# A change to a kernel

A Trainium2 kernel in raw Bass. Each change is traced through the code before it is run; then its result is given, and at the end why.

## The inputs

From the reference program:

~~~python
kernel_name = 'mk_adaln_d1_jaxref_r8_70cb84'
~~~

The reference program's inputs, by name, type and shape:

~~~text
L0_attn_hidden_states: float32 [16, 512, 128]
L0_attn_Wq: float32 [128, 128]
L0_attn_Wk: float32 [128, 128]
L0_attn_Wv: float32 [128, 128]
L0_attn_Wb: float32 [128, 8]
L0_attn_conv_q_w: float32 [128, 4]
L0_attn_conv_k_w: float32 [128, 4]
L0_attn_conv_v_w: float32 [128, 4]
L0_attn_fir_short_w: float32 [8, 16, 3]
L0_attn_fir_long_w: float32 [8, 16, 31]
L0_attn_floor_W: float32 [128, 8]
L0_attn_floor_b: float32 [8]
L0_attn_fus_W1: float32 [128, 256]
L0_attn_fus_b1: float32 [256]
L0_attn_fus_W2: float32 [256, 32]
L0_attn_fus_b2: float32 [32]
L0_attn_norm_pf_w: float32 [16]
L0_attn_norm_o_w: float32 [16]
L0_attn_Wo: float32 [128, 128]
L0_ffn_router_w1: float32 [128, 128]
L0_ffn_router_w2: float32 [128, 16]
L0_ffn_w1: float32 [16, 128, 256]
L0_ffn_w2: float32 [16, 128, 256]
L0_ffn_w3: float32 [16, 256, 128]
L0_c: float32 [16, 128]
L0_wmod: float32 [128, 768]
~~~

## The kernel

This version passes the check below. Parts that the changes do not touch are left out, as marked.

~~~python
from contextlib import ExitStack
import concourse.bass as bass
from concourse import mybir
FP = mybir.dt.float32
U32 = mybir.dt.uint32
ALU = mybir.AluOpType
ACT = mybir.ActivationFunctionType
AXX = mybir.AxisListType.X
P = 128
NB, S, D = 16, 512, 128
NH, DH = 8, 16
C = 32
NCH = S // C
NJ = S // P
TAPS, FIR_S, FIR_L = 4, 3, 31
NF = 256
NG = 4
E, DFF, CAP, RH = 16, 256, 32, 128
NQ, G2 = 4, 2
NI = NB * G2
# ... lines 21 to 30 left out
def steps(eng, n, body, first=2):
# ... lines 32 to 36 left out
def skewed(eng, n, parts):
# ... lines 38 to 42 left out
    first, last = (3 - low) // 2 * 2, (n - top) // 2 * 2
# ... lines 44 to 50 left out
def after(eng, sem, t, ago, per=1, at=None, alone=False):
# ... lines 52 to 56 left out
def landed(eng, sems, t, u, dmas=1):
    eng.wait_ge(sems[u], (t - u + 2) * 8 * dmas)
class Ctx:
    def __init__(self, nc, stack):
        self.nc, self.stack = nc, stack
    def sb(self, name, shape, dt=FP):
        return self.stack.enter_context(self.nc.sbuf_tensor(name, shape, dt))
    def ps(self, name):
        return self.stack.enter_context(self.nc.psum_tensor(name, [P, 512], FP))
    def sem(self, name):
        return self.stack.enter_context(self.nc.semaphore(name))
def stage_setup(nc, g, a):
    DRAWN = 3 + 3 * NQ + NB // 2 - 1
    with ExitStack() as stack:
# ... lines 71 to 84 left out
        w_in, c_ready = k.sem("w_in"), k.sem("c_ready")
        cleared, drawn, c_turned = k.sem("cleared"), k.sem("drawn"), k.sem("c_turned")
        mod_ready, dve_done = k.sem("mod_ready"), k.sem("dve_done0")
        gate_ready, row_ready, rows_moved = k.sem("gate_ready"), k.sem("row_ready"), k.sem("rows_moved")
        act_done, full_ready = k.sem("act_done"), k.sem("full_ready")
# ... lines 90 to 95 left out
        def _(sp):
            sp.dma_start(c_in[:, :], a.c).then_inc(c_ready, 16)
            sp.dma_start(wmod[:, :], a.wmod).then_inc(c_ready, 16)
            for dst, src in weights[::2]:
# ... lines 100 to 113 stand in the diff
        def _(act):
            for dst, src in weights[1::2]:
                act.dma_start(dst, src, allow_slow_non_contiguous=True).then_inc(w_in, 16)
# ... lines 117 to 119 left out
            act.activation(gates_row[:, :, :], ps_row[0:NB, 0:2 * D].rearrange("b (k d) -> b k d", k=2),
                           ACT.Copy).then_inc(act_done, 1)
# ... lines 122 to 168 left out
        def _(dve):
# ... lines 170 to 200 left out
            heads = pairs(g.head_ones[:, 0:P:DH])
# ... lines 202 to 211 left out
FIRST = -10
D_K, D_Q, D_KT, D_W, D_KG, D_T, D_A = 3, 6, 6, 5, 5, 4, 4
def need(eng, sem, n, per=1):
    if n >= 0:
        eng.wait_ge(sem, (n + 1) * per)
def unit(n):
    return n if 0 <= n < NCH else None
def stage_front(nc, g, a):
    with ExitStack() as stack:
        k = Ctx(nc, stack)
        W = NB * C
        x_in = [k.sb(f"f_x_in{u}", [P, 4, D]) for u in range(3)]
        st, mv = k.sb("f_st", [P, 4, 6]), k.sb("f_mv", [P, 4, 2])
        dev, rstd, shift = k.sb("f_dev", [P, 4]), k.sb("f_rstd", [P, 4]), k.sb("f_shift", [P, 4])
# ... lines 226 to 229 left out
        v_pad = [k.sb(f"f_v_pad{u}", [P, NB, FIR_S - 1 + C]) for u in range(2)]
# ... lines 231 to 233 left out
        v_tok = [k.sb(f"f_v_tok{u}", [P, W]) for u in range(2)]
        short, s_tok = k.sb("f_short", [P, W]), [k.sb(f"f_s_tok{u}", [P, W]) for u in range(2)]
        sm_tok = [k.sb(f"f_sm_tok{u}", [P, NB, 32]) for u in range(2)]
# ... lines 237 to 253 stand in the diff
        names = """ln_step ln_var ln_root ln_inv ln_ready xh_ready x_ps h_ready halo_ready
                   k_ps v_ps q_ps f0_ps f1_ps sm_ps silu_k silu_v silu_q square_k square_q gelu_0 gelu_1
# ... lines 256 to 262 stand in the diff
        own = [*s.values(), *xs_in, *v_out, *s_out, *sm_out, *o_out]
# ... lines 264 to 270 stand in the diff
                if n is not None:
                    bank[kind, n] = len(count) % 2
# ... lines 273 to 285 left out
        def _(sp):
# ... lines 287 to 289 left out
                             .rearrange("b p d -> p b d")).then_inc(xs_in[n % 3], 16)
            def store(dst, t, src, sems):
# ... lines 292 to 302 stand in the diff
                    need(sp, s["o_copied"], i)
                    store(a.o_tok, i, o_tok[i % 2][:, :], o_out)
                m = unit(i + 4)
                if m is not None:
                    need(sp, s["sm_halved"], m)
                    store(a.logits, m, sm_half[m % 2][:, :, :].rearrange("p b r -> p (b r)"), sm_out)
# ... lines 309 to 317 stand in the diff
            done = 0
# ... lines 319 to 323 left out
            for i in range(FIRST, NCH):
                t, n = unit(i + 5), unit(i + 9)
                if t is not None:
                    need(pool, s["short_done"], t - 2)
                    if t == 0:
                        pool.memset(v_pad[0][:, :, 0:FIR_S - 1], 0.0).then_inc(s["v_halo"], 1)
# ... lines 330 to 348 left out
                if t is not None:
# ... lines 350 to 355 left out
                    pool.tensor_tensor(gamma[:, :, :], bn[:, :, :], inv[:, :, :], ALU.mult).then_inc(s["gamma_ready"], 1)
        @block.scalar
        def _(act):
            def take_valid(out, wide):
                for n in range(G2):
                    last = act.activation(by_seq(out[:, :])[:, :, n * DH:(n + 1) * DH],
# ... lines 362 to 367 stand in the diff
                    need(act, s["nk_inv"], t - 1)
                    act.activation(root[:, :, :], sm_tok[t % 2][:, :, 12:14], ACT.Sqrt, bias=g.eps_l2[:, :]).then_inc(s["nk_root"], 1)
                n = unit(i + 9)
                if n is not None:
                    need(act, s["ln_var"], n)
                    need(act, s["ln_ready"], n - 1)
                    act.activation(dev[:, :], mv[:, :, 1], ACT.Sqrt, bias=g.eps_ln[:, :]).then_inc(s["ln_root"], 1)
                if t is not None:
                    need(act, s["gamma_ready"], t - 1)
                    act.activation(beta[:, :, :], sm_tok[t % 2][:, :, 10:12], ACT.Tanh, scale=0.5).then_inc(s["beta_ready"], 1)
                    if t >= 2:
                        act.wait_ge(sm_out[t % 2], 16 * (t // 2))
                    act.activation(sm_half[t % 2][:, :, :], sm_tok[t % 2][:, :, 0:16], ACT.Copy).then_inc(s["sm_halved"], 1)
# ... lines 381 to 538 left out
        def _(dve):
# ... lines 540 to 552 left out
            by_head = lambda x: x[:, :].rearrange("p (n d) -> p n d", d=DH)
            wide = lambda x: x[:, :, :].rearrange("p b g -> p (b g)").unsqueeze(2).broadcast_to([P, NI, DH])
            for i in range(FIRST, NCH):
                d, t3, t4, t, n, n1 = unit(i), unit(i + 3), unit(i + 4), unit(i + 5), unit(i + 9), unit(i + 10)
# ... lines 557 to 564 left out
                    dve.tensor_tensor(r[:, :], ps_r[:, :], w_tok[d % D_W][:, :], ALU.subtract).then_inc(s["r_ready"], 1)
# ... lines 566 to 569 left out
                if n is not None:
                    need(dve, s["ln_root"], n)
                    need(dve, s["xh_ready"], n - 1)
                    dve.reciprocal(rstd[:, :], dev[:, :]).then_inc(s["ln_inv"], 1)
                    need(dve, s["ln_inv"], n)
                    dve.scalar_tensor_tensor(shift[:, :], mv[:, :, 0], -1.0, rstd[:, :], ALU.mult, ALU.mult).then_inc(s["ln_ready"], 1)
                if t3 is not None:
                    need(dve, s["gl_ps"], t3)
                    need(dve, s["TT_ready"], t3 - 4)
                    dve.transpose(L[t3 // 2 % 2][:, t3 % 2, :, :], ps_a[:, :].rearrange("p (n i) -> p i n", i=C)).then_inc(s["L_taken"], 1)
                    need(dve, s["ga_ps"], t3)
                    need(dve, s["o_ps"], t3 - D_A)
                    dve.tensor_tensor(attn[t3 % D_A][:, :, :], ps_b[:, :].rearrange("p (n i) -> p n i", i=C),
                                      g.causal[:, :].unsqueeze(1).broadcast_to([P, NI, C]), ALU.mult).then_inc(s["attn_ready"], 1)
                part(0, 4)
                if d is not None:
                    need(dve, s["u_ps"], d)
                    need(dve, s["s_ps"], d - 1)
                    need(dve, s["u_copied"], d - 1)
                    dve.transpose(u_wide[:, :], ps_a[:, :]).then_inc(s["u_ready"], 1)
# ... lines 590 to 598 stand in the diff
                    dve.transpose(kg_cm[t4 % D_KG][:, :], kg_tok[:, :]).then_inc(s["kg_ready"], 1)
                part(4, 9)
                if t is not None:
                    need(dve, s["silu_k"], t)
# ... lines 603 to 612 stand in the diff
                    dve.transpose(o_wide[:, :], ps_b[:, :]).then_inc(s["o_turned"], 1)
# ... lines 614 to 619 stand in the diff
                    dve.scalar_tensor_tensor(y, v_pad[t % 2][:, :, 1:1 + C], g.w_short[:, 1:2], y, ALU.mult, ALU.add).then_inc(s["short_step"], 1)
                    need(dve, s["short_step"], 2 * t + 1)
                    dve.scalar_tensor_tensor(y, v_pad[t % 2][:, :, 2:2 + C], g.w_short[:, 2:3], y, ALU.mult, ALU.add).then_inc(s["short_done"], 1)
                    need(dve, s["short_done"], t)
                    if t >= 2:
                        dve.wait_ge(s_out[t % 2], 16 * (t // 2))
                    dve.transpose(s_tok[t % 2][:, :], short[:, :]).then_inc(s["s_turned"], 1)
# ... lines 627 to 644 left out
                if i % 2 == 1:
                    for m in (i + 1, i + 2):
# ... lines 647 to 653 stand in the diff
def stage_back(nc, g, a):
# ... lines 655 to 670 stand in the diff
        normed, nT = k.sb("b_normed", [P, W]), [k.sb(f"b_nT{u}", [P, W]) for u in range(2)]
        x1, xh = ([k.sb(f"b_{n}{u}", [P, 4, D]) for u in range(2)] for n in ("x1", "xh"))
        st, mv = k.sb("b_st", [P, 4, 6]), k.sb("b_mv", [P, 4, 2])
        rstd, shift = k.sb("b_rstd", [P, 4]), k.sb("b_shift", [P, 4])
        hT, rh, lg = [k.sb(f"b_hT{u}", [P, W]) for u in range(2)], k.sb("b_rh", [P, W]), [k.sb(f"b_lg{u}", [E, W]) for u in range(2)]
# ... lines 676 to 687 stand in the diff
        quad = lambda q: slice(32 * q, 32 * q + 32)
        heads = lambda x: x[:, :].rearrange("p (n d) -> p n d", d=DH)
# ... lines 690 to 702 stand in the diff
                sp.dma_start(o_in[t % 3][:, :], a.o_tok[t]).then_inc(so_in[t % 3], 16)
# ... lines 704 to 716 stand in the diff
            for i in range(LAST):
                t = unit(i - 1)
                if unit(i + 3) is not None:
                    load_unit(i + 3)
                if t is not None:
                    need(sp, s["x1_ready"], t)
                    for b in range(4):
                        sp.dma_start(a.rows(a.out, t, b), x1[t % 2][quad(b), :, :]).then_inc(x1_out[t % 2], 16)
                    need(sp, s["xh_ready"], t)
                    for b in range(4):
                        sp.dma_start(a.rows(a.xh2, t, b), xh[t % 2][quad(b), :, :]).then_inc(xh_out[t % 2], 16)
                t = unit(i - 3)
                if t is not None:
# ... lines 730 to 735 stand in the diff
        @block.gpsimd
        def _(pool):
            done = 0
            def inverse_root(out, src, eps, sem):
                nonlocal done
                done += 1
                pool.tensor_scalar(out, src, eps, None, ALU.add).then_inc(s["eps_added"], 1)
                pool.wait_ge(s["eps_added"], done)
                pool.tensor_tensor(out, out, minus_half[:, :], ALU.pow).then_inc(sem, 1)
            pool.memset(minus_half[:, :], -0.5).then_inc(s["exponent"], 1)
            pool.wait_ge(s["exponent"], 1)
            for i in range(LAST):
                m = unit(i - 1)
                if m is not None:
                    need(pool, s["var_ready"], m)
                    need(pool, s["xh_ready"], m - 1)
                    inverse_root(rstd[:, :], mv[:, :, 1], LN_EPS, s["rstd_ready"])
# ... lines 753 to 773 stand in the diff
                    need(act, s["o_ps"], m)
# ... lines 775 to 777 left out
                    act.activation(x1[m % 2][:, :, :].rearrange("p b d -> p (b d)"), ps_o[m % 2][:, :], ACT.Copy).then_inc(s["x1_ready"], 1)
                if l is not None:
# ... lines 780 to 782 left out
                    act.activation(lg[l % 2][:, :], ps_r2[0:E, :], ACT.Copy).then_inc(s["lg_ready"], 1)
                if t is not None:
                    need(act, s["acc_ready"], t)
                    need(act, s["sums_ready"], t - 1)
                    act.activation(sq[:, :], acc[t % 2][:, :], ACT.Square).then_inc(s["sq_ready"], 1)
                    need(act, s["sums_ready"], t)
                    need(act, s["normed_ready"], t - 1)
                    act.activation(factor[:, :], sums[:, :], ACT.Sqrt, bias=g.eps_rms[:, :]).then_inc(s["factor_root"], 1)
                if m is not None:
# ... lines 792 to 794 left out
                        act.wait_ge(xh_out[m % 2], 64 * (m // 2))
# ... lines 796 to 852 stand in the diff
                    need(pe, s["rh_ready"], n - 1)
# ... lines 854 to 861 stand in the diff
                    pe.matmul(ps_o[t % 2][:, :], g.ident[:, :], x_in[t % 3][:, :], start=True, stop=False, skip_group_check=True).then_inc(s["x_ps"], 1)
        @block.vector
        def _(dve):
            done = 0
            def then(*ins):
                nonlocal done
                done += len(ins)
                for x in ins:
# ... lines 870 to 879 stand in the diff
                                       g.floor_b[:, :].unsqueeze(1).broadcast_to([P, 4 * NB, G2]), ALU.add))
                then(dve.tensor_tensor(top[:, :], z[:, :, 0], z[:, :, 1], ALU.max))
                then(dve.tensor_tensor(top[:, :], top[:, :], z[:, :, 2], ALU.max))
# ... lines 883 to 889 stand in the diff
                then(dve.tensor_tensor(top[:, :], z[:, :, 0], z[:, :, 1], ALU.add),
                     dve.tensor_scalar(z[:, :, 3], z[:, :, 3], 0.5, 0.5, ALU.mult, ALU.add),
                     dve.tensor_scalar(zf[:, :], zf[:, :], -0.5 * CMAX, 1.0 - 0.5 * CMAX, ALU.mult, ALU.add))
                then(dve.tensor_tensor(top[:, :], top[:, :], z[:, :, 2], ALU.add),
                     dve.tensor_tensor(z[:, :, 3], z[:, :, 3], zf[:, :], ALU.mult))
                then(dve.reciprocal(top[:, :], top[:, :]),
                     dve.tensor_scalar(zf[:, :], z[:, :, 3], -1.0, 1.0, ALU.mult, ALU.add))
                then(dve.tensor_tensor(top[:, :], top[:, :], zf[:, :], ALU.mult))
                then(dve.tensor_tensor(z[:, :, 0:3], z[:, :, 0:3], top[:, :].unsqueeze(2).broadcast_to([P, 4 * NI, 3]), ALU.mult))
                dve.tensor_tensor(z[:, :, 2], z[:, :, 2], nq[:, :], ALU.mult).then_inc(s["gates_ready"], 1)
            def gate_long(j, f):
                need(dve, s["y_ps"], 4 * j + f)
# ... lines 902 to 927 stand in the diff
                    need(dve, s["t_ps"], n)
                    need(dve, s["r1_ps"], n - 2)
                    dve.tensor_tensor(seqs(hT[n % 2]), seqs(ps_t), g.mod[:, CB, :].unsqueeze(2).broadcast_to([P, NB, C]), ALU.mult).then_inc(s["hT_ready"], 1)
                if t is not None:
                    need(dve, s["prod_step"], 3 * t + 1)
                    dve.tensor_tensor(acc[t % 2][:, :], acc[t % 2][:, :], by_v[:, :], ALU.add).then_inc(s["add_step"], 1)
# ... lines 934 to 939 stand in the diff
                    for c in range(4):
                        dve.bn_stats(st[:, c, :], x1[m % 2][:, c, :]).then_inc(s["st_ready"], 1)
                    need(dve, s["st_ready"], 4 * m + 3)
                    need(dve, s["rstd_ready"], m - 1)
                    need(dve, s["shift_ready"], m - 1)
                    for c in range(4):
# ... lines 946 to 965 stand in the diff
                    dve.scalar_tensor_tensor(heads(normed), heads(acc[t % 2]), DH ** 0.5, factor[:, :].unsqueeze(2).broadcast_to([P, NI, DH]),
                                             ALU.mult, ALU.mult).then_inc(s["normed_ready"], 1)
# ... lines 968 to 975 stand in the diff
        lg = k.sb("route_lg", [P, 2, S])
# ... lines 977 to 985 left out
        loaded, step, neg_ready, exp_ready = k.sem("route_in"), k.sem("route_step"), k.sem("neg_ready"), k.sem("exp_ready")
# ... lines 987 to 1034 left out
def stage_experts(nc, g, a):
    with ExitStack() as stack:
# ... lines 1037 to 1039 left out
        AHEAD = 4
# ... lines 1041 to 1053 left out
        w_in, got_in = [k.sem(f"expert_in{u}") for u in range(3)], [k.sem(f"got_in{u}") for u in range(AHEAD)]
# ... lines 1055 to 1066 left out
        def _(pool):
# ... lines 1068 to 1073 left out
            def add(t):
# ... lines 1075 to 1126 left out
        def _(dve):
# ... lines 1128 to 1136 left out
            for t in range(E):
# ... lines 1138 to 1140 left out
                for m in range(2):
                    last = dve.tensor_tensor(gu[:, m, :], act_g[:, m, :], ps_v[m][:, :], ALU.mult)
# ... lines 1143 to 1147 left out
                for n in range(NGR):
                    last = dve.scalar_tensor_tensor(y[t % 2][:, n * D:(n + 1) * D], ps_y[:, n * D:(n + 1) * D],
# ... lines 1150 to 1154 left out
def adaln_block_kernel(nc, L0_attn_hidden_states, L0_attn_Wq, L0_attn_Wk, L0_attn_Wv, L0_attn_Wb, L0_attn_conv_q_w,
# ... lines 1156 to 1162 left out
    def dram(name, shape):
        return nc.dram_tensor(name, shape, FP).ap()
    a.v_tok, a.s_tok, a.o_tok = (dram(n + "_tok_dram", [NCH, P, NB * C]) for n in "vso")
    a.logits = dram("logits_dram", [NCH, P, NB * 16])
    a.gate_rows = dram("gate_rows_dram", [2, NB, D])
# ... lines 1168 to 1170 left out
    a.windows = [bass.AP(a.band.tensor, 2 * C + q * C * BAND, [[1, C], [BAND, C], [1, 2 * C]]) for q in range(NQ)]
# ... lines 1172 to 1174 left out
    with ExitStack() as stack:
        k = Ctx(nc, stack)
        g.constants = k.sem("constants")
        g.ident, g.head_ones = k.sb("ident", [P, P]), k.sb("head_ones", [P, P])
        g.causal, g.pair_mask = k.sb("causal", [P, C]), k.sb("pair_mask", [P, C])
# ... lines 1180 to 1186 stand in the diff
        g.w_short, g.w_long = k.sb("w_short", [P, FIR_S]), k.sb("w_long", [P, FIR_L])
        g.fus_b1, g.fus_b2, g.floor_b = k.sb("fus_b1", [P, 2]), k.sb("fus_b2", [P, G2 * NG]), k.sb("floor_b", [P, G2])
        g.w_norm, g.pf_sq = k.sb("w_norm", [P, 3]), k.sb("pf_sq", [P, DH])
# ... lines 1190 to 1195 stand in the diff
            (g.fus_W1[:, :], L0_attn_fus_W1), (g.Wo[:, :], L0_attn_Wo),
            (g.rw1[:, :], L0_ffn_router_w1), (g.rw2[:, :], L0_ffn_router_w2),
# ... lines 1198 to 1201 left out
            (g.floor_b[:, :], bass.AP(L0_attn_floor_b.tensor, 0, [[2, NQ], [0, C], [1, 2]])),
            (g.pf_sq[:, :], row(L0_attn_norm_pf_w).broadcast_to([P, DH])),
# ... lines 1204 to 1209 stand in the diff
_INS = ['L0_attn_hidden_states', 'L0_attn_Wq', 'L0_attn_Wk', 'L0_attn_Wv', 'L0_attn_Wb', 'L0_attn_conv_q_w',
        'L0_attn_conv_k_w', 'L0_attn_conv_v_w', 'L0_attn_fir_short_w', 'L0_attn_fir_long_w', 'L0_attn_floor_W',
# ... lines 1212 to 1215 left out
def kernel(**inputs):
# ... lines 1217 to 1222 left out
    for name in _INS:
        x = _np.ascontiguousarray(inputs[name])
        arrays[f"in_{name}_dram"] = x
        args.append(nc.dram_tensor(f"in_{name}_dram", x.shape, _mybir.dt.from_np(x.dtype), kind="ExternalInput").ap())
    for i, (shape, dtype) in enumerate(_OUTS):
        dt = _mybir.dt.from_np(_np.dtype(dtype))
        args.append(nc.dram_tensor(f"out_{i}_dram", shape, dt, kind="ExternalOutput").ap())
# ... lines 1230 to 1233 left out
~~~

## The check

Each version is built for the chip and then run in the instruction-level simulator with its race detector on. The run must end, and the outputs must be finite and agree with the reference within bounds. A version can fail by a data race, a semaphore race, a deadlock, NaN or inf, wrong values, a read of memory that it has not written, or a refusal by the build. The simulator fills memory that was never written with NaN and refuses most reads of bytes that still belong to an earlier tile. The race detector takes semaphore waits and drains, with what follows from them, as order. Queue order serves between TensorE's matmuls and transposes, except in the row-tile case below; on another engine it does not order a compute instruction's write after an earlier compute instruction's read, whatever the distance. It also counts as data races, when nothing orders them, two engines on one PSUM bank and 32-partition quadrant, reads included; two matmuls from different row tiles of one tiling mode into one bank and quadrant; and two Pool instructions in which different Q7 cores both read or both write the same 16 partitions, the cores being counted from each operand's start partition. A wait on an engine's compute instruction covers its earlier compute instructions. Most reads of SBUF or PSUM bytes last written under another tensor's name are refused, padding included.

## Change 1, to the kernel above

~~~diff
--- before.py
+++ after.py
@@ -100,14 +100,9 @@
                 sp.dma_start(dst, src, allow_slow_non_contiguous=True).then_inc(w_in, 16)
             sp.wait_ge(act_done, GATE_ROWS_DONE)
             sp.dma_start(a.gate_rows.rearrange("k b d -> b k d"), gates_row[:, :, :]).then_inc(rows_moved, 16)
-            sp.wait_ge(rows_moved, 16)
-            for bp in range(4):
-                sp.dma_start(g.gb_rows[32 * bp:32 * bp + 32, :, :, :],
-                             a.gate_rows[1].rearrange("(t h e) d -> h t e d", t=2, h=4)[bp:bp + 1]
-                             .broadcast_to([32, 2, 2, D])).then_inc(rows_moved, 16)
             sp.wait_ge(band_ready, 2)
             sp.dma_start(a.band, band[:, :]).then_inc(band_out, 16)
-            sp.wait_ge(rows_moved, 16 * 5)
+            sp.wait_ge(rows_moved, 16)
             sp.wait_ge(band_out, 16)
             sp.wait_ge(w_in, 16 * len(weights))
         @block.scalar
@@ -237,17 +232,19 @@
         sm_half = [k.sb(f"f_sm_half{u}", [P, NB, 16]) for u in range(2)]
         root, inv = k.sb("f_root", [P, NB, G2]), k.sb("f_inv", [P, NB, G2])
         beta, bn, gamma = k.sb("f_beta", [P, NB, G2]), k.sb("f_bn", [P, NB, G2]), k.sb("f_gamma", [P, NB, G2])
-        kg_tok, kg_cm = k.sb("f_kg_tok", [P, W]), [k.sb(f"f_kg_cm{u}", [P, W]) for u in range(D_KG)]
+        kg_tok, kg_cm = short, [k.sb(f"f_kg_cm{u}", [P, W]) for u in range(D_KG)]
         w_tok = [k.sb(f"f_w_tok{u}", [P, W]) for u in range(D_W)]
         heads_k, heads_q = k.sb("f_heads_k", [P, NB, G2, C]), k.sb("f_heads_q", [P, NB, G2, C])
         L = [k.sb(f"f_L{u}", [P, 2, C, C]) for u in range(2)]
         prod = k.sb("f_prod", [P, 2 * 240])
-        TT = [k.sb(f"f_TT{u}", [P, NI * C]) for u in range(D_T)]
+        TT_all = k.sb("f_TT", [P, D_T, NI * C])
+        TT = [TT_all[:, u, :] for u in range(D_T)]
         attn = [k.sb(f"f_attn{u}", [P, NI, C]) for u in range(D_A)]
         r = k.sb("f_r", [P, W])
         u_wide, u_tok = k.sb("f_u_wide", [P, NB * 64]), k.sb("f_u_tok", [P, W])
+        o_wide = u_wide
         state = [k.sb(f"f_state{u}", [P, W]) for u in range(2)]
-        o_wide, o_tok = k.sb("f_o_wide", [P, NB * 64]), [k.sb(f"f_o_tok{u}", [P, W]) for u in range(2)]
+        o_tok = [k.sb(f"f_o_tok{u}", [P, W]) for u in range(2)]
         ps_p = [k.ps(f"ps_p{u}") for u in range(2)]
         ps_r, ps_s = k.ps("ps_r"), k.ps("ps_s")
         ps_a, ps_b = (stack.enter_context(nc.psum_tensor(n, [P, 2 * W], FP)) for n in ("ps_a", "ps_b"))
@@ -256,7 +253,7 @@
                    v_halo k_turned v_turned short_step short_done s_turned sm_turned sm_halved
                    nk_root nk_inv beta_ready pool_step gamma_ready kg_turned kg_ready w_ready heads_ready
                    gl_ps ga_ps L_taken attn_ready L_masked solved TT_ready
-                   state_ready r_ps r_ready u_ps u_ready u_copied s_ps o1_ps o_ps o_turned o_copied""".split()
+                   state_ready r_ps r_ready u_ps u_ready u_copied s_ps o1_ps o_ps o_turned o_copied fir_ready""".split()
         s = {n: nc.alloc_semaphore(name="f_" + n) for n in names}
         xs_in = [nc.alloc_semaphore(name=f"f_xs_in{u}") for u in range(3)]
         v_out, s_out, sm_out, o_out = ([nc.alloc_semaphore(name=f"f_{n}_out{u}") for u in range(2)] for n in ("v", "s", "sm", "o"))
@@ -264,7 +261,13 @@
         quad = lambda q: slice(32 * q, 32 * q + 32)
         by_seq = lambda x: x.rearrange("p (b c) -> p b c", b=NB)
         SOLVE = 60
+        every_TT = TT_all[:, :, :].rearrange("p t n -> p (t n)")
+        window = every_TT[:, NB * D:].rearrange("p (c w k) -> p c w k", c=C, w=2)
+        w_in = nc.alloc_semaphore(name="f_w_in")
+        own.append(w_in)
         block = stack.enter_context(nc.Block())
+        def v_of(t):
+            return g.v0[:, t, :, :].rearrange("p b c -> p (b c)") if t < 4 else v_tok[t % 2][:, :]
         bank, before, count = {}, {}, []
         for i in range(FIRST, NCH):
             for kind, n in [(x, unit(i + 5)) for x in ("k", "v", "q", "f0", "f1", "sm")] + [("x", unit(i + 9))]:
@@ -292,11 +295,14 @@
                 sp.dma_start(dst[t], src).then_inc(sems[t % 2], 16)
             for n in range(3):
                 load_x(n)
+            for q in range(NQ):
+                sp.dma_start(window[quad(q), :, :, :], a.windows[q]).then_inc(w_in, 16)
             for i in range(FIRST, NCH):
                 t = unit(i + 5)
                 if t is not None:
                     need(sp, s["v_turned"], t)
-                    store(a.v_tok, t, v_tok[t % 2][:, :], v_out)
+                    if t >= 3:
+                        store(a.v_tok, t, v_of(t), v_out)
                     need(sp, s["s_turned"], t)
                     store(a.s_tok, t, s_tok[t % 2][:, :], s_out)
                 if unit(i) is not None:
@@ -309,9 +315,11 @@
                 n = unit(i + 12)
                 if n is not None and n >= 3:
                     load_x(n)
-            for sems in (v_out, s_out, sm_out, o_out):
+            for sems in (s_out, sm_out, o_out):
                 for sem in sems:
                     sp.wait_ge(sem, 16 * NCH // 2)
+            for u, n in ((0, 6), (1, 7)):
+                sp.wait_ge(v_out[u], 16 * n)
         @block.gpsimd
         def _(pool):
             pool.memset(state[1][:, :], 0.0).then_inc(s["state_ready"], 1)
@@ -362,6 +370,9 @@
                                           by_seq(wide[:, :])[:, :, 48 * n:48 * n + DH], ACT.Copy)
                 return last
             for i in range(FIRST, NCH):
+                if i == FIRST + 2:
+                    act.wait_ge(w_in, 64)
+                    act.activation(g.fir[:, :, :, :], window[:, :, :, ::-1], ACT.Copy).then_inc(s["fir_ready"], 1)
                 t = unit(i + 4)
                 if t is not None:
                     need(act, s["sm_turned"], t)
@@ -590,9 +601,10 @@
                 if t4 is not None:
                     need(dve, s["gamma_ready"], t4)
                     need(dve, s["kg_ready"], t4 - 1)
+                    need(dve, s["s_turned"], t4)
                     dve.tensor_tensor(by_head(kg_tok), by_head(k_tok[t4 % D_KT]), wide(gamma), ALU.mult).then_inc(s["kg_turned"], 1)
                     need(dve, s["r_ready"], t4 - D_W)
-                    dve.tensor_tensor(by_head(w_tok[t4 % D_W]), by_head(v_tok[t4 % 2]), wide(bn), ALU.mult).then_inc(s["w_ready"], 1)
+                    dve.tensor_tensor(by_head(w_tok[t4 % D_W]), v_of(t4).rearrange("p (n d) -> p n d", d=DH), wide(bn), ALU.mult).then_inc(s["w_ready"], 1)
                     need(dve, s["kg_turned"], t4)
                     need(dve, s["r_ps"], t4 - D_KG)
                     need(dve, s["heads_ready"], t4 - D_KG)
@@ -603,10 +615,10 @@
                     need(dve, s["s_ps"], t - D_KT)
                     dve.transpose(k_tok[t % D_KT][:, :], k_cm[t % D_K][:, :]).then_inc(s["k_turned"], 1)
                     need(dve, s["silu_v"], t)
-                    if t >= 2:
-                        dve.wait_ge(v_out[t % 2], 16 * (t // 2))
+                    if t >= 6:
+                        dve.wait_ge(v_out[t % 2], 16 * ((t - 3) // 2 if t % 2 else (t - 4) // 2))
                     need(dve, s["w_ready"], t - 2)
-                    dve.transpose(by_seq(v_tok[t % 2][:, :]), v_pad[t % 2][:, :, FIR_S - 1:]).then_inc(s["v_turned"], 1)
+                    dve.transpose(by_seq(v_of(t)), v_pad[t % 2][:, :, FIR_S - 1:]).then_inc(s["v_turned"], 1)
                 if d is not None:
                     need(dve, s["o_ps"], d)
                     need(dve, s["o_copied"], d - 1)
@@ -614,6 +626,7 @@
                 if t is not None:
                     need(dve, s["v_halo"], t)
                     need(dve, s["s_turned"], t - 1)
+                    need(dve, s["kg_ready"], t - 1)
                     y = by_seq(short[:, :])
                     dve.tensor_scalar(y, v_pad[t % 2][:, :, 0:C], g.w_short[:, 0:1], None, ALU.mult).then_inc(s["short_step"], 1)
                     need(dve, s["short_step"], 2 * t)
@@ -647,7 +660,8 @@
                         if unit(m) is not None:
                             need(dve, s["solved"], (m // 2 + 1) * SOLVE - 1)
                             need(dve, s["u_ps"], m - D_T)
-                            dve.transpose(TT[m % D_T][:, :].rearrange("p (n i) -> p i n", i=C), L[m // 2 % 2][:, m % 2, :, :]).then_inc(s["TT_ready"], 1)
+                            need(dve, s["fir_ready"], 0)
+                            dve.transpose(TT[m % D_T].rearrange("p (n i) -> p i n", i=C), L[m // 2 % 2][:, m % 2, :, :]).then_inc(s["TT_ready"], 1)
     nc.clear_and_free_semaphores(own)
     with nc.Block():
         pass
@@ -655,16 +669,16 @@
     with ExitStack() as stack:
         k = Ctx(nc, stack)
         W = NB * C
-        v_all, sm_all = k.sb("b_v_all", [P, NCH, NB, C]), k.sb("b_sm_all", [P, NCH, NB, 16])
+        v_rest, sm_all = k.sb("b_v_rest", [P, NCH - 3, NB, C]), k.sb("b_sm_all", [P, NCH, NB, 16])
         s_in, o_in, x_in = ([k.sb(f"b_{n}_in{u}", [P, W]) for u in range(3)] for n in "sox")
-        window, fir = k.sb("b_window", [P, C, 2, C]), k.sb("b_fir", [P, C, 2, C])
         y_all = [k.sb(f"b_y{u}", [P, 4, NB, C]) for u in range(2)]
-        gate = [k.sb(f"b_gate{u}", [P, 4 * NI, NG]) for u in range(3)]
+        gate = [k.sb(f"b_gate{u}", [P, 4 * NI, NG]) for u in range(2)]
         floor = k.sb("b_floor", [P, 4 * NI])
         top, nq = k.sb("b_top", [P, 4 * NI]), k.sb("b_nq", [P, 4 * NI])
         minus_half = k.sb("b_minus_half", [P, 4])
+        rb = k.sb("b_rb", [NB, RH])
         ga_rows, WoB = k.sb("b_ga_rows", [P, NB, D]), k.sb("b_WoB", [P, NB, D])
-        rb = k.sb("b_rb", [NB, RH])
+        ga_in, gb_in = k.sem("b_ga_in"), k.sem("b_gb_in")
         acc, sq = [k.sb(f"b_acc{u}", [P, W]) for u in range(2)], k.sb("b_sq", [P, W])
         by_v, by_o = k.sb("b_by_v", [P, W]), k.sb("b_by_o", [P, W])
         sums, factor = k.sb("b_sums", [P, NI]), k.sb("b_factor", [P, NI])
@@ -676,12 +690,11 @@
         ps_y = [k.ps(f"b_ps_y{u}") for u in range(2)]
         ps_o = [k.ps(f"b_ps_o{u}") for u in range(2)]
         ps_t, ps_r1, ps_r2 = k.ps("b_ps_t"), k.ps("b_ps_r1"), k.ps("b_ps_r2")
-        names = """fir_ready WoB_ready rb_ps rb_ready y_ps y_ready gate_step shifted gates_exp q_root factor_root exponent eps_added gates_ready
+        names = """WoB_ready rb_ps rb_ready y_ps y_ready gate_step shifted gates_exp q_root factor_root exponent eps_added gates_ready
                    prod_step add_step acc_ready sq_ready sums_step sums_ready factor_ready normed_ready nT_ready
                    x_ps o_ps x1_ready st_ready var_ready rstd_ready shift_ready xh_ready
                    t_ps hT_ready r1_ps rh_ready r2_ps lg_ready""".split()
         s = {n: k.sem("b_" + n) for n in names}
-        w_in, ga_in = k.sem("b_w_in"), k.sem("b_ga_in")
         sm_q, v_q = [k.sem(f"b_sm_q{u}") for u in range(4)], [k.sem(f"b_v_q{u}") for u in range(4)]
         so_in, xs_in = [k.sem(f"b_so_in{u}") for u in range(3)], [k.sem(f"b_xs_in{u}") for u in range(3)]
         x1_out, xh_out, lg_out = ([k.sem(f"b_{n}_out{u}") for u in range(2)] for n in ("x1", "xh", "lg"))
@@ -690,13 +703,20 @@
         seqs = lambda x: x[:, :].rearrange("p (b c) -> p b c", c=C)
         LAST = NCH + 3
         block = stack.enter_context(nc.Block())
+        def v_of(t):
+            return g.v0[:, t, :, :] if t < 4 else v_rest[:, t - 3, :, :]
+        def sm_of(j):
+            return sm_all[:, 4 * j:4 * j + 4, :, :].rearrange("p t b n -> p (t b) n")
+        def fir_step(t):
+            return (t // 4 + 1, t % 4) if unit(t) is not None and t // 4 + 1 < 4 else None
         def gate_of(n, t):
-            return gate[t // 4 % 3][:, t % 4 * NI:(t % 4 + 1) * NI, n:n + 1].broadcast_to([P, NI, DH])
+            return gate[t // 4 % 2][:, t % 4 * NI:(t % 4 + 1) * NI, n:n + 1].broadcast_to([P, NI, DH])
         @block.sync
         def _(sp):
             def load_quarter(j):
+                first = 3 if j == 1 else 4 * j
                 sp.dma_start(sm_all[:, 4 * j:4 * j + 4, :, :], a.logits[4 * j:4 * j + 4].rearrange("t p n -> p t n")).then_inc(sm_q[j], 16)
-                sp.dma_start(v_all[:, 4 * j:4 * j + 4, :, :], a.v_tok[4 * j:4 * j + 4].rearrange("t p n -> p t n")).then_inc(v_q[j], 16)
+                sp.dma_start(v_rest[:, first - 3:4 * j + 1, :, :], a.v_tok[first:4 * j + 4].rearrange("t p n -> p t n")).then_inc(v_q[j], 16)
             def load_unit(t):
                 need(sp, s["prod_step"], 3 * (t - 3) + 2)
                 sp.dma_start(s_in[t % 3][:, :], a.s_tok[t]).then_inc(so_in[t % 3], 16)
@@ -704,13 +724,15 @@
                 need(sp, s["x_ps"], t - 3)
                 for b in range(4):
                     sp.dma_start(x_in[t % 3][quad(b), :], a.rows(a.x, t, b)).then_inc(xs_in[t % 3], 16)
-            for q in range(NQ):
-                sp.dma_start(window[quad(q), :, :, :], a.windows[q]).then_inc(w_in, 16)
-            load_quarter(0)
+            sp.dma_start(sm_all[:, 0:4, :, :], a.logits[0:4].rearrange("t p n -> p t n")).then_inc(sm_q[0], 16)
             load_unit(0)
+            sp.dma_start(ga_rows[:, :, :], a.gate_rows[0:1].broadcast_to([P, NB, D])).then_inc(ga_in, 16)
+            for bp in range(4):
+                sp.dma_start(g.gb_rows[32 * bp:32 * bp + 32, :, :, :],
+                             a.gate_rows[1].rearrange("(t h e) d -> h t e d", t=2, h=4)[bp:bp + 1]
+                             .broadcast_to([32, 2, 2, D])).then_inc(gb_in, 16)
+            load_unit(1)
             load_quarter(1)
-            load_unit(1)
-            sp.dma_start(ga_rows[:, :, :], a.gate_rows[0:1].broadcast_to([P, NB, D])).then_inc(ga_in, 16)
             load_unit(2)
             load_quarter(2)
             load_quarter(3)
@@ -730,6 +752,7 @@
                     need(sp, s["lg_ready"], t)
                     sp.dma_start(a.route.rearrange("b e s -> e b s")[:, :, t * C:(t + 1) * C],
                                  lg[t % 2][:, :].rearrange("e (b c) -> e b c", c=C)).then_inc(lg_out[t % 2], 16)
+            sp.wait_ge(gb_in, 64)
             for n, sems in ((64, x1_out), (64, xh_out), (16, lg_out)):
                 for sem in sems:
                     sp.wait_ge(sem, n * NCH // 2)
@@ -753,21 +776,18 @@
         @block.scalar
         def _(act):
             def gate_functions(j):
-                z, zf = gate[j % 3], floor
+                z, zf = gate[j % 2], floor
                 act.wait_ge(sm_q[j], 16)
                 need(act, s["gates_ready"], j - 1)
-                act.activation(nq[:, :].rearrange("p (n g) -> p n g", g=G2), sm_all[:, 4 * j:4 * j + 4, :, 14:16].rearrange("p t b g -> p (t b) g"),
+                act.activation(nq[:, :].rearrange("p (n g) -> p n g", g=G2), sm_of(j)[:, :, 14:16],
                                ACT.Sqrt, bias=g.eps_l2[:, :]).then_inc(s["q_root"], 1)
                 need(act, s["shifted"], j)
                 act.activation(z[:, :, 3], z[:, :, 3], ACT.Tanh, scale=0.5)
                 act.activation(zf[:, :], zf[:, :], ACT.Tanh, scale=0.5)
                 act.activation(z[:, :, 0:3], z[:, :, 0:3], ACT.Exp).then_inc(s["gates_exp"], 1)
-            act.wait_ge(w_in, 64)
-            act.activation(fir[:, :, :, :], window[:, :, :, ::-1], ACT.Copy).then_inc(s["fir_ready"], 1)
             gate_functions(0)
             act.wait_ge(s["rb_ps"], 1)
             act.activation(rb[:, :], ps_r1[0:NB, 0:RH], ACT.Copy).then_inc(s["rb_ready"], 1)
-            gate_functions(1)
             for i in range(LAST):
                 t, m, n, l = unit(i), unit(i - 1), unit(i - 2), unit(i - 3)
                 if m is not None:
@@ -796,57 +816,55 @@
                     for c in range(4):
                         last = act.activation(xh[m % 2][:, c, :], x1[m % 2][:, c, :], ACT.Identity, bias=shift[:, c:c + 1], scale=rstd[:, c:c + 1])
                     last.then_inc(s["xh_ready"], 1)
-                if t is not None and t % 4 == 2 and t // 4 + 2 < 4:
-                    gate_functions(t // 4 + 2)
+                if t is not None and t % 4 == 0 and t // 4 + 1 < 4:
+                    gate_functions(t // 4 + 1)
                 if n is not None:
                     need(act, s["r1_ps"], n)
                     need(act, s["r2_ps"], n - 1)
                     act.activation(rh[:, :], ps_r1[:, :], ACT.Silu).then_inc(s["rh_ready"], 1)
         @block.tensor
         def _(pe):
-            v_cols = v_all[:, :, :, :].rearrange("p t b c -> p c (t b)")
+            v0_cols, v_cols = g.v0[:, :, :, :].rearrange("p t b c -> p c (t b)"), v_rest[:, :, :, :].rearrange("p t b c -> p c (t b)")
             def long_fir(j, f, half):
                 if half == 0:
                     need(pe, s["y_ready"], 4 * j + f - 2)
-                    if f == 0:
+                    if f == 0 and j > 0:
                         pe.wait_ge(v_q[j], 16)
-                lo = max(4 * j - 1, 0) * NB
-                n = (4 * j + 3) * NB - lo
+                n = 48 if j == 0 else 64
                 for c in range(8 * f + 4 * half, 8 * f + 4 * half + 4):
                     for q in range(NQ):
                         out = ps_y[f % 2][quad(q), (c - 8 * f) * 64:(c - 8 * f + 1) * 64]
-                        pe.matmul(out, fir[quad(q), c, 1, :], v_cols[quad(q), c, 4 * j * NB:(4 * j + 4) * NB], start=True, stop=False, skip_group_check=True)
-                        last = pe.matmul(out[:, 64 - n:], fir[quad(q), c, 0, :], v_cols[quad(q), c, lo:lo + n], start=False, stop=True, skip_group_check=True)
+                        now = v0_cols[quad(q), c, :] if j == 0 else v_cols[quad(q), c, (4 * j - 3) * NB:(4 * j + 1) * NB]
+                        past = v0_cols[quad(q), c, 0:n] if j == 0 else v_cols[quad(q), c, (4 * j - 4) * NB:4 * j * NB]
+                        pe.matmul(out, g.fir[quad(q), c, 1, :], now, start=True, stop=False, skip_group_check=True)
+                        last = pe.matmul(out[:, 64 - n:], g.fir[quad(q), c, 0, :], past, start=False, stop=True, skip_group_check=True)
                 if half == 1:
                     last.then_inc(s["y_ps"], 1)
             pe.matmul(ps_r1[0:NB, 0:RH], g.mod[:, SB_, :], g.rw1[:, :], start=True, stop=True).then_inc(s["rb_ps"], 1)
-            pe.wait_ge(s["fir_ready"], 1)
             for f in range(4):
                 for half in range(2):
                     long_fir(0, f, half)
             for i in range(LAST):
                 t, m, n, l = unit(i), unit(i - 1), unit(i - 2), unit(i - 3)
+                if m is not None:
+                    need(pe, s["nT_ready"], m)
+                    need(pe, s["WoB_ready"], 0)
+                    for b in range(NB):
+                        last = pe.matmul(ps_o[m % 2][quad(b % 4), b // 4 * D:(b // 4 + 1) * D], nT[m % 2][:, b * C:(b + 1) * C], WoB[:, b, :],
+                                         start=False, stop=True, skip_group_check=True)
+                    last.then_inc(s["o_ps"], 1)
                 if n is not None:
                     need(pe, s["xh_ready"], n)
                     need(pe, s["hT_ready"], n - 1)
                     for c in range(4):
                         last = pe.transpose(ps_t[:, c * P:(c + 1) * P], xh[n % 2][:, c, :], g.ident[:, :])
                     last.then_inc(s["t_ps"], 1)
-                if m is not None:
-                    need(pe, s["nT_ready"], m)
-                    if m == 0:
-                        pe.wait_ge(s["WoB_ready"], 1)
-                    for b in range(NB):
-                        last = pe.matmul(ps_o[m % 2][quad(b % 4), b // 4 * D:(b // 4 + 1) * D], nT[m % 2][:, b * C:(b + 1) * C], WoB[:, b, :],
-                                         start=False, stop=True, skip_group_check=True)
-                    last.then_inc(s["o_ps"], 1)
                 if l is not None:
                     need(pe, s["rh_ready"], l)
                     need(pe, s["lg_ready"], l - 1)
                     pe.matmul(ps_r2[0:E, :], g.rw2[:, :], rh[:, :], start=True, stop=True).then_inc(s["r2_ps"], 1)
-                fir_step = (t // 4 + 1, t % 4) if t is not None and t // 4 + 1 < 4 else None
-                if fir_step:
-                    long_fir(*fir_step, 0)
+                if fir_step(i):
+                    long_fir(*fir_step(i), 0)
                 if n is not None:
                     if n == 0:
                         pe.wait_ge(s["rb_ready"], 1)
@@ -854,8 +872,8 @@
                     pe.matmul(ps_r1[:, :], rb[:, :], g.ident[0:NB, 0:NB].unsqueeze(2).broadcast_to([NB, NB, C]), start=True, stop=False)
                     need(pe, s["hT_ready"], n)
                     pe.matmul(ps_r1[:, :], g.rw1[:, :], hT[n % 2][:, :], start=False, stop=True).then_inc(s["r1_ps"], 1)
-                if fir_step:
-                    long_fir(*fir_step, 1)
+                if fir_step(i):
+                    long_fir(*fir_step(i), 1)
                 if t is not None:
                     pe.wait_ge(xs_in[t % 3], 64 * (t // 3 + 1))
                     need(pe, s["x1_ready"], t - 2)
@@ -870,10 +888,11 @@
                     x.then_inc(s["gate_step"], 1)
                 dve.wait_ge(s["gate_step"], done)
             def gates_before(j):
-                z, zf, r = gate[j % 3], floor, sm_all[:, 4 * j:4 * j + 4, :, :].rearrange("p t b n -> p (t b) n")
+                z, zf, r = gate[j % 2], floor, sm_of(j)
                 dve.wait_ge(sm_q[j], 16)
                 need(dve, s["gates_ready"], j - 1)
-                need(dve, s["prod_step"], 3 * (4 * j - 9) + 2)
+                need(dve, s["prod_step"], 3 * (4 * j - 5) + 2)
+                need(dve, s["y_ready"], 4 * j - 5)
                 then(dve.tensor_tensor(z[:, :, :].rearrange("p (n g) k -> p n (g k)", g=G2), r[:, :, 0:8],
                                        g.fus_b2[:, :].unsqueeze(1).broadcast_to([P, 4 * NB, 8]), ALU.add),
                      dve.tensor_tensor(zf[:, :].rearrange("p (n g) -> p n g", g=G2), r[:, :, 8:10],
@@ -883,7 +902,7 @@
                 dve.tensor_tensor(z[:, :, 0:3], z[:, :, 0:3], top[:, :].unsqueeze(2).broadcast_to([P, 4 * NI, 3]), ALU.subtract)\
                    .then_inc(s["shifted"], 1)
             def gates_after(j):
-                z, zf = gate[j % 3], floor
+                z, zf = gate[j % 2], floor
                 need(dve, s["q_root"], j)
                 then(dve.reciprocal(nq[:, :], nq[:, :]))
                 need(dve, s["gates_exp"], j)
@@ -902,26 +921,27 @@
                 need(dve, s["gates_ready"], j)
                 need(dve, s["add_step"], 2 * (4 * (j - 2) + 3) + 1)
                 dst = y_all[j % 2][:, :, :, :].rearrange("p t b c -> p (t b) c")[:, :, 8 * f:8 * f + 8]
-                by = gate[j % 3][:, f // 2:4 * NI:G2, 1:2].broadcast_to([P, 4 * NB, 8])
+                by = gate[j % 2][:, f // 2:4 * NI:G2, 1:2].broadcast_to([P, 4 * NB, 8])
                 dve.tensor_tensor(dst, ps_y[f % 2][:, :].rearrange("p (c n) -> p n c", c=8), by, ALU.mult).then_inc(s["y_ready"], 1)
             gates_before(0)
+            gates_after(0)
+            for f in range(4):
+                gate_long(0, f)
             dve.wait_ge(ga_in, 16)
             dve.tensor_tensor(WoB[:, :, :], ga_rows[:, :, :], g.Wo[:, :].unsqueeze(1).broadcast_to([P, NB, D]), ALU.mult).then_inc(s["WoB_ready"], 1)
-            gates_after(0)
-            gates_before(1)
-            for f in range(4):
-                gate_long(0, f)
-            gates_after(1)
             for i in range(LAST):
                 t, m, n, l = unit(i), unit(i - 1), unit(i - 2), unit(i - 3)
+                if fir_step(i - 1):
+                    gate_long(*fir_step(i - 1))
                 if t is not None:
                     dve.wait_ge(so_in[t % 3], 32 * (t // 3 + 1))
-                    dve.wait_ge(v_q[t // 4], 16)
+                    if t >= 4:
+                        dve.wait_ge(v_q[t // 4], 16)
                     need(dve, s["gates_ready"], t // 4)
                     need(dve, s["normed_ready"], t - 2)
                     need(dve, s["acc_ready"], t - 1)
                     dve.tensor_tensor(heads(acc[t % 2]), heads(s_in[t % 3]), gate_of(0, t), ALU.mult).then_inc(s["prod_step"], 1)
-                    dve.tensor_tensor(heads(by_v), v_all[:, t, :, :].rearrange("p b (g d) -> p (b g) d", d=DH), gate_of(3, t), ALU.mult)\
+                    dve.tensor_tensor(heads(by_v), v_of(t).rearrange("p b (g d) -> p (b g) d", d=DH), gate_of(3, t), ALU.mult)\
                        .then_inc(s["prod_step"], 1)
                     dve.tensor_tensor(heads(by_o), heads(o_in[t % 3]), gate_of(2, t), ALU.mult).then_inc(s["prod_step"], 1)
                 if n is not None:
@@ -934,6 +954,9 @@
                     need(dve, s["prod_step"], 3 * t + 2)
                     need(dve, s["y_ready"], 4 * (t // 4) + 3)
                     dve.tensor_tensor(by_o[:, :], by_o[:, :], y_all[t // 4 % 2][:, t % 4, :, :].rearrange("p b c -> p (b c)"), ALU.add).then_inc(s["add_step"], 1)
+                if t is not None:
+                    need(dve, s["add_step"], 2 * t + 1)
+                    dve.tensor_tensor(acc[t % 2][:, :], acc[t % 2][:, :], by_o[:, :], ALU.add).then_inc(s["acc_ready"], 1)
                 if m is not None:
                     need(dve, s["x1_ready"], m)
                     need(dve, s["var_ready"], m - 1)
@@ -946,20 +969,16 @@
                         last = dve.bn_aggr(mv[:, c, :], st[:, c, :])
                     last.then_inc(s["var_ready"], 1)
                 if t is not None:
-                    need(dve, s["add_step"], 2 * t + 1)
-                    dve.tensor_tensor(acc[t % 2][:, :], acc[t % 2][:, :], by_o[:, :], ALU.add).then_inc(s["acc_ready"], 1)
-                    if t // 4 + 1 < 4:
-                        gate_long(t // 4 + 1, t % 4)
-                if m is not None:
-                    need(dve, s["rstd_ready"], m)
-                    dve.scalar_tensor_tensor(shift[:, :], mv[:, :, 0], -1.0, rstd[:, :], ALU.mult, ALU.mult).then_inc(s["shift_ready"], 1)
-                if t is not None:
                     need(dve, s["sq_ready"], t)
                     dve.tensor_tensor(heads(sq), heads(sq), g.pf_sq[:, :].unsqueeze(1).broadcast_to([P, NI, DH]), ALU.mult).then_inc(s["sums_step"], 1)
                     need(dve, s["sums_step"], t)
                     dve.tensor_reduce(sums[:, :], heads(sq), AXX, ALU.add).then_inc(s["sums_ready"], 1)
-                    if t % 4 == 2 and t // 4 + 2 < 4:
-                        gates_before(t // 4 + 2)
+                if m is not None:
+                    need(dve, s["rstd_ready"], m)
+                    dve.scalar_tensor_tensor(shift[:, :], mv[:, :, 0], -1.0, rstd[:, :], ALU.mult, ALU.mult).then_inc(s["shift_ready"], 1)
+                if t is not None:
+                    if t % 4 == 0 and t // 4 + 1 < 4:
+                        gates_before(t // 4 + 1)
                     need(dve, s["factor_root"], t)
                     dve.reciprocal(factor[:, :], factor[:, :]).then_inc(s["factor_ready"], 1)
                     need(dve, s["factor_ready"], t)
@@ -968,8 +987,8 @@
                     need(dve, s["normed_ready"], t)
                     need(dve, s["o_ps"], t - 2)
                     dve.transpose(nT[t % 2][:, :], normed[:, :]).then_inc(s["nT_ready"], 1)
-                    if t % 4 == 2 and t // 4 + 2 < 4:
-                        gates_after(t // 4 + 2)
+                    if t % 4 == 0 and t // 4 + 1 < 4:
+                        gates_after(t // 4 + 1)
 def stage_route(nc, g, a):
     with ExitStack() as stack:
         k = Ctx(nc, stack)
@@ -1180,7 +1199,6 @@
         g.eps_ln, g.eps_l2, g.eps_rms = k.sb("eps_ln", [P, 1]), k.sb("eps_l2", [P, 1]), k.sb("eps_rms", [P, 1])
         g.full_s, g.row_base = k.sb("full_s", [P, 1]), k.sb("row_base", [P, 2])
         g.mod, g.mod_slot = k.sb("mod", [P, 6, NB]), k.sb("mod_slot", [P, 2, NB])
-        g.gb_rows = k.sb("gb_rows", [P, 2, 2, D])
         g.Wconv, g.small_w = k.sb("Wconv", [P, 3, TAPS, D]), k.sb("small_w", [P, 5, D])
         g.fus_W1, g.Wo = k.sb("fus_W1", [P, NF]), k.sb("Wo", [P, D])
         g.rw1, g.rw2 = k.sb("rw1", [P, RH]), k.sb("rw2", [RH, E])
@@ -1190,6 +1208,7 @@
         g.slot_row, g.slot_w = k.sb("slot_row", [P, E, 4], U32), k.sb("slot_w", [P, E, 4])
         g.slot_row_flat = g.slot_row[:, :, :].rearrange("p e n -> p (e n)")
         g.slot_w_flat = g.slot_w[:, :, :].rearrange("p e n -> p (e n)")
+        g.fir, g.v0 = k.sb("fir", [P, C, 2, C]), k.sb("v0", [P, 4, NB, C])
         row = lambda w: w.rearrange("(o n) -> o n", o=1)
         col = lambda w: w.rearrange("(n o) -> n o", o=1)
         g.weights = [
@@ -1204,6 +1223,7 @@
         ] + [(g.w_norm[:, n:n + 1], bass.AP(w.tensor, 0, [[0, NH], [1, DH], [1, 1]])) for n, w in enumerate((L0_attn_norm_pf_w, L0_attn_norm_o_w))]
         stage_setup(nc, g, a)
         stage_front(nc, g, a)
+        g.gb_rows = k.sb("gb_rows", [P, 2, 2, D])
         stage_back(nc, g, a)
         stage_route(nc, g, a)
         stage_experts(nc, g, a)
~~~

### Trace

1. Hunks in order.
- Setup: the four `g.gb_rows` DMAs go; the final wait on `rows_moved` falls from 80 to 16.
- Front allocations: `kg_tok = short`, `o_wide = u_wide`; `TT` becomes slices of `f_TT` [P,4,1024].
- Front names: `fir_ready`, `f_w_in`, `window` inside `f_TT`, `v_of`.
- SP front: window DMAs; v stores only for t >= 3; final waits 6 and 7.
- ACT front: at i = -8 it writes `g.fir`.
- DVE front: waits on `s_turned`, `kg_ready` and `fir_ready`; `v_of` operands.
- Back allocations: `v_rest` (13 units), two `gate` slots, semaphores `ga_in` and `gb_in`.
- Back SP: new load order, `gb_rows` loaded here. ACT: gate functions at t%4 == 0. PE: fir from `g.fir`, the output matmul before the transposes. DVE: `gate_long` one trip later, acc/stat/sum blocks reordered.
- Outer: `g.fir` and `g.v0` added; `gb_rows` allocated after the front.

2. `gb_rows`: is it written before use, and under its name? The back stage issues four DMAs, each adding 16 to `gb_in`, and SP ends with `sp.wait_ge(gb_in, 64)`. Only the full total is awaited, as the Trainium skill's DMA page asks. The source `a.gate_rows` is complete at `sp.wait_ge(rows_moved, 16)` in setup. Closed.

3. `window` size: `every_TT` has 4*1024 = 4096 elements; `NB * D` = 2048, leaving 2048 = 32*2*32. It covers slots 2 and 3. Four DMAs add 64; ACT waits 64 before the copy to `g.fir`. The first TT transpose is at i = -1 with m = 0, 1, after `need(dve, s["fir_ready"], 0)`, and every TT write has that wait. SP issues the loads before its loop, so ACT at i = -8 cannot block for ever. `a.band` is awaited in setup through `band_out`. `f_w_in` joins `own` before the clear. Closed.

4. `short` as `kg_tok`: trip i writes kg for t4 = i+4, after `need(dve, s["s_turned"], t4)`, so the transpose that read `short` for that unit (trip i-1) has finished. `kg_turned` precedes the transpose into `kg_cm`, and the new `short` for t = i+5 waits `kg_ready` at t-1 = t4. For t = 0 this is skipped and nothing was there. Both directions hold.

5. v stores. Odd t: 3,5,...,15, seven. Even t: 4,...,14, six. The final waits match. Slot reuse: t=6 waits 16*1 (store 4); t=7 waits 16*2 (stores 3, 5); t=15 waits 16*6 (3 to 13). Slot writes at t=4 and t=5 have no earlier occupant. Each wait needs every increment issued so far on its semaphore. Readers of v: w at t4 goes after `s_turned` t4, and that DVE instruction follows `v_turned`. Closed.

6. `u_wide` as `o_wide`. Writers on DVE: `dve.transpose(u_wide[:, :], ps_a[:, :])` and `dve.transpose(o_wide[:, :], ps_b[:, :])`. The name `take_valid(out, wide)` on ACT and the semaphores `u_copied`/`o_copied` show ACT as reader of both.
Is o(d) written over u(d) while ACT reads? The DVE waits `o_ps` d. The output product needs `u_tok`, so PE would have waited for `u_copied` d; the PE lines are left out, but the dataflow demands it.
Is u(d+1) written over o(d) while ACT reads? The waits are `u_ps` d+1, `s_ps` d, `u_copied` d. None names `o_copied` d; `need(dve, s["o_copied"], d - 1)` stands only before the next o transpose, after the u write.

7. Could another wait cover it? A wait on a later ACT instruction would. For trips up to i = 6, `need(dve, s["ln_root"], n)` comes before the u write. ACT issues `ln_root` near the top of its trip, so it covers an `o_copied` from the previous trip if that copy stands in it. From i = 7 on, n = i+9 is 16 or more and `unit` returns None, so that wait is gone. In trip 15, t3, t4, t and n are all None. The remaining route is `r_ps` 15, from the state of d = 14. If ACT makes that state after its o copy, the race is closed; if before, or if DVE makes it, nothing orders the two. Lines 381 to 538 and 557 to 564 hold this and are left out. The state does not need the o copy, and the DVE issues `o_turned` late in its trip. No printed line closes this write after read on different engines. Contrast: the `short` alias received a wait in both directions, this one received none.

8. Back indices. `v_rest` index 0 is unit 3. `load_quarter(1)`: v_rest[0:5] from 3:8; quarter 2: [5:9] from 8:12; quarter 3: [9:13] from 12:16. `long_fir` j=1: now = entries 1..4 (units 4..7), past = 0..3 (units 3..6). j=3: now 9..12, past 8..11. j=0: past 48 columns into out[:, 16:]. All right. `v_q[1]` was awaited before j=2 reads entry 4. `g.v0` and `g.fir` come from the finished front.

9. `gate` with two slots. gates_before(2) at t=4 waits `prod_step` 3*3+2 (unit 3) and `y_ready` index 3; both are issued earlier. gates_before(3) at t=8 waits `y_ready` 7, given by gate_long(1,3) at i=4. gate_long(1,0) at i=1 needs `gates_ready` 1, given at i=0. Unit 4's add waits `y_ready` 7, issued at the start of i=4. PE long_fir(1,2) at i=2 waits `y_ready` 4, given at DVE i=1. No cycle.

10. ACT against DVE at i=4: ACT copies x1, squares after `acc_ready`, waits `sums_ready`, roots, normalises after `shift_ready`, then runs gate_functions(2), waiting `shifted`. DVE gives acc, stats, sums, shift, gates_before, then waits `factor_root`, then `q_root` and `gates_exp` in gates_after. The orders agree. PE's output matmul needs `nT_ready` m from the previous DVE trip. Closed.

11. Space: the front grows by 16384 (fir, v0) less 2048 (gb_rows), 2048 (kg_tok) and 4096 (o_wide), so 8192 bytes; setup grows by 14336 bytes, experts by 16384. Allocation lines are left out, so no total can be formed.

12. Weighing: every index, count and wait in the back stage closes, as do the v and window moves. The one access without a printed guard is the DVE write of `u_wide` at d+1 over ACT's read of the same bytes as `o_wide` at d, from trip 7 on and most bare at 15. The likeliest failure is a data race there; an order hidden in ACT's state copy would make it a pass.

Verdict before the run: it fails with a data race (chance of passing: 50 in 100).

### Result

The version failed with a data race.

~~~text
RaceCondition: Single-core race (core 0)
WRITE(f_u_wide) without proper synchronization with prior op READ(f_u_wide) which is Activation instruction #458, but this WRITE is only synchronized with Activation instructions through #457.
Prior Instruction I-1678 : ACT Activation wait:S[f_o_out0]>=96 out=[dt.float32@f_o_tok0_set:[[512, 128], [32, 16], [1, 16]]] in=[dt.float32@f_u_wide_set:[[1024, 128], [64, 16], [1, 16]], 0, 1, 0] func=ActivationFunctionType.Copy 
Current Instruction I-11785 : DVE StreamTranspose wait:S[f_u_copied]>=13 out=[dt.float32@f_u_wide_set:[[1024, 128], [1, 1024]]] in=[dt.float32@ps_a_set:[[1024, 128], [1, 1024]]]  update:S[f_u_ready]++1
~~~

## Trying a fix

Steps 6 and 7 found this fault. The message shows it one unit before the last trips: Activation #458 reads o of unit 12, DVE writes u of unit 13 after `u_copied` 13, ordered only through #457. `o_wide = u_wide` set it off; the u transpose needs `o_copied` too.

~~~diff
--- before.py
+++ after.py
@@ -598,4 +598,5 @@
                     need(dve, s["s_ps"], d - 1)
                     need(dve, s["u_copied"], d - 1)
+                    need(dve, s["o_copied"], d - 1)
                     dve.transpose(u_wide[:, :], ps_a[:, :]).then_inc(s["u_ready"], 1)
                 if t4 is not None:
~~~

The u transpose of unit d now follows the o copy of unit d - 1, which closes the write after read. A deadlock would need ACT to copy u of d before o of d - 1; the message shows the o read of unit 12 issued before the u write of unit 13, so the order agrees. The opposite direction rests on `o_ps` likely following `u_copied`. The remaining risk is a second fault in the back stage, which the stopped run likely never reached. Chance of passing: 83 in 100.

The patched version passed the check.

The run confirms that with this wait the version passes, though the patched version was not run on a chip. It cures the fault: the u transpose must now follow the last reader of the shared bytes. What it gives up is the overlap of that transpose with the previous unit's output copy. That `o_ps` follows `u_copied` was a guess at left-out lines, and the forecast marked it as likely.

## Why change 1 failed

The rule comes from the check's text: a write must be ordered after another engine's earlier read of the same bytes by semaphore waits or drains, or by what follows from them. Before the change `o_wide` was its own tensor, `f_o_wide`, so no such pair existed. The Trainium skill's architecture page calls unsynchronised access to one memory a real hazard. A chip could thus overwrite an output before it is copied; whether timing does so was not run.

The trace in hindsight. The forecast was right: step 6 found the missing wait, and step 7 tested whether another one covers it. The failing run settles step 7's open doubt, since no hidden order covered the copy of unit 12, and the patched version's pass bears the cause out.

Step 12's "from trip 7 on and most bare at 15" rested on left-out lines: the reported write is in trip 13, and trips 7 to 12 are not shown to race. In those trips other waits likely reached past the copy; `unit(i + 3)` becomes None at i = 13. Step 6's claim that PE waits for `u_copied` d also rested on left-out lines and dataflow; no run reported a race in that direction. The counts in steps 3, 5, 8, 9 and 11 recompute correctly.

To carry over. When two scratch buffers are merged into one, check for each writer that a wait or drain, direct or through others, orders it after the other use's last reader, in both directions, and check the final trips, where guards tied to earlier pipeline stages have dropped out.
